# Reordering of the query low-half split on the Vector engine and of the value projection against the last attention-weighting block on TensorE

A Trainium2 kernel in raw Bass, reviewed for correctness before it was run.

## The reference

~~~python
import numpy as np
import jax
import jax.numpy as jnp
def _softmax(x, axis=-1):
    return jax.nn.softmax(x, axis=axis)
def _gelu(x):
    return jax.nn.gelu(x, approximate=True)
def _silu(x):
    return jax.nn.silu(x)
def _sigmoid(x):
    return jax.nn.sigmoid(x)
def _layernorm(x, axis=-1, eps=1e-05):
    m = jnp.mean(x, axis=axis, keepdims=True)
    v = jnp.var(x, axis=axis, keepdims=True)
    return (x - m) / jnp.sqrt(v + eps)
def _scatter_add(tgt, idx, src, axis=0):
    return tgt.at[idx].add(src)
def _segment_sum(src, seg, n):
    return jax.ops.segment_sum(src, seg, n)
kernel_name = 'mk_adaln_attn_ffn_d1_seqx_r8_682e4a'
def setup_inputs(seed: int=0):
    np.random.seed(seed)
    _w = jnp.asarray
    def _rec_inputs():
        import jax
        import jax.numpy as jnp
        _rk = jax.random.key(seed)
        x = -0.000125 + 0.9999 * jax.random.normal(jax.random.fold_in(_rk, 1), (4, 256, 256), jnp.float32)
        _lenS = 256 - jax.random.randint(jax.random.fold_in(_rk, 7), (4,), 0, max(1, 256 // 4) + 1, jnp.int32)
        _lenS2 = 256 - jax.random.randint(jax.random.fold_in(_rk, 8), (4,), 0, max(1, 256 // 4) + 1, jnp.int32)
        fside_BxSxS_0 = -1.52775e-05 + 0.999936 * jax.random.normal(jax.random.fold_in(_rk, 11), (4, 256, 256), jnp.float32)
        cond_512 = -5.03954e-05 + 1.00559 * jax.random.normal(jax.random.fold_in(_rk, 12), (4, 64), jnp.float32)
        return (x, fside_BxSxS_0, cond_512)
    x, fside_BxSxS_0, cond_512 = _rec_inputs()
    def _L0_cond_setup():
        import jax, jax.numpy as jnp
        from jax import lax
        import numpy as np
        B, T, C, TD = (8, 256, 256, 64)
        def _bi_wkv(r, k, v, w, u, time_emb):
            tf = jax.nn.sigmoid(jnp.sum(time_emb, axis=-1))[:, None, None]
            decay = jnp.exp(-jnp.exp(w.astype(jnp.float32)))[None, :] * (0.5 + 0.5 * tf[:, :, 0])
            kf = k.astype(jnp.float32)
            vf = v.astype(jnp.float32)
            ek = jnp.exp(jnp.minimum(kf, 30.0))
            ekv = ek * vf
            def step(carry, x):
                a, b = carry
                ekv_t, ek_t = x
                a = a * decay + ekv_t
                b = b * decay + ek_t
                return ((a, b), (a, b))
            ekv_t = jnp.swapaxes(ekv, 0, 1)
            ek_t = jnp.swapaxes(ek, 0, 1)
            init = (jnp.zeros_like(decay), jnp.zeros_like(decay))
            _, (nf, df) = lax.scan(step, init, (ekv_t, ek_t))
            _, (nb, db) = lax.scan(step, init, (ekv_t, ek_t), reverse=True)
            nf = jnp.swapaxes(nf, 0, 1)
            df = jnp.swapaxes(df, 0, 1)
            nb = jnp.swapaxes(nb, 0, 1)
            db = jnp.swapaxes(db, 0, 1)
            euk = jnp.exp(jnp.minimum(u.astype(jnp.float32)[None, None, :] + kf, 30.0))
            num = nf + nb - ekv + euk * vf
            den = df + db - ek + euk
            base = jax.nn.sigmoid(r.astype(jnp.float32)) * (num / jnp.maximum(den, 1e-08))
            out = base * (0.8 + 0.2 * tf)
            return out.astype(r.dtype)
        key = jax.random.key(seed)
        ks = jax.random.split(key, 6)
        return {'r': jax.random.normal(ks[0], (B, T, C), dtype=jnp.float32), 'k': jax.random.normal(ks[1], (B, T, C), dtype=jnp.float32), 'v': jax.random.normal(ks[2], (B, T, C), dtype=jnp.float32), 'w': jax.random.normal(ks[3], (C,), dtype=jnp.float32), 'u': jax.random.normal(ks[4], (C,), dtype=jnp.float32), 'time_emb': jax.random.normal(ks[5], (B, TD), dtype=jnp.float32)}
    _L0_cond_all = _L0_cond_setup()
    _L0_cond_in = {k: v for k, v in _L0_cond_all.items() if k in ('w', 'u')}
    del _L0_cond_all
    def _L0_attn_setup():
        import jax, jax.numpy as jnp
        import numpy as np
        import math
        D_MODEL = 256
        NUM_HEADS = 16
        HEAD_DIM = D_MODEL // NUM_HEADS
        key = jax.random.key(seed)
        k_x, k_wqkv, k_bqkv, k_wo, k_bo = jax.random.split(key, 5)
        B, S = (2, 256)
        scale = 1.0 / math.sqrt(D_MODEL)
        return {'x': jax.random.normal(k_x, (B, S, D_MODEL), dtype=jnp.float32), 'w_qkv': jax.random.normal(k_wqkv, (3 * D_MODEL, D_MODEL), dtype=jnp.float32) * scale, 'b_qkv': jax.random.normal(k_bqkv, (3 * D_MODEL,), dtype=jnp.float32) * 0.01, 'w_out': jax.random.normal(k_wo, (D_MODEL, D_MODEL), dtype=jnp.float32) * scale, 'b_out': jax.random.normal(k_bo, (D_MODEL,), dtype=jnp.float32) * 0.01}
    _L0_attn_all = _L0_attn_setup()
    _L0_attn_in = {k: v for k, v in _L0_attn_all.items() if k in ('w_qkv', 'b_qkv', 'w_out', 'b_out')}
    del _L0_attn_all
    def _L0_cond2_setup():
        import jax, jax.numpy as jnp
        from jax import lax
        import numpy as np
        B, T, C, TD = (8, 256, 256, 64)
        def _bi_wkv(r, k, v, w, u, time_emb):
            tf = jax.nn.sigmoid(jnp.sum(time_emb, axis=-1))[:, None, None]
            decay = jnp.exp(-jnp.exp(w.astype(jnp.float32)))[None, :] * (0.5 + 0.5 * tf[:, :, 0])
            kf = k.astype(jnp.float32)
            vf = v.astype(jnp.float32)
            ek = jnp.exp(jnp.minimum(kf, 30.0))
            ekv = ek * vf
            def step(carry, x):
                a, b = carry
                ekv_t, ek_t = x
                a = a * decay + ekv_t
                b = b * decay + ek_t
                return ((a, b), (a, b))
            ekv_t = jnp.swapaxes(ekv, 0, 1)
            ek_t = jnp.swapaxes(ek, 0, 1)
            init = (jnp.zeros_like(decay), jnp.zeros_like(decay))
            _, (nf, df) = lax.scan(step, init, (ekv_t, ek_t))
            _, (nb, db) = lax.scan(step, init, (ekv_t, ek_t), reverse=True)
            nf = jnp.swapaxes(nf, 0, 1)
            df = jnp.swapaxes(df, 0, 1)
            nb = jnp.swapaxes(nb, 0, 1)
            db = jnp.swapaxes(db, 0, 1)
            euk = jnp.exp(jnp.minimum(u.astype(jnp.float32)[None, None, :] + kf, 30.0))
            num = nf + nb - ekv + euk * vf
            den = df + db - ek + euk
            base = jax.nn.sigmoid(r.astype(jnp.float32)) * (num / jnp.maximum(den, 1e-08))
            out = base * (0.8 + 0.2 * tf)
            return out.astype(r.dtype)
        key = jax.random.key(seed)
        ks = jax.random.split(key, 6)
        return {'r': jax.random.normal(ks[0], (B, T, C), dtype=jnp.float32), 'k': jax.random.normal(ks[1], (B, T, C), dtype=jnp.float32), 'v': jax.random.normal(ks[2], (B, T, C), dtype=jnp.float32), 'w': jax.random.normal(ks[3], (C,), dtype=jnp.float32), 'u': jax.random.normal(ks[4], (C,), dtype=jnp.float32), 'time_emb': jax.random.normal(ks[5], (B, TD), dtype=jnp.float32)}
    _L0_cond2_all = _L0_cond2_setup()
    _L0_cond2_in = {k: v for k, v in _L0_cond2_all.items() if k in ('w', 'u')}
    del _L0_cond2_all
    def _L0_ffn_setup():
        import jax, jax.numpy as jnp
        import numpy as np
        D_MODEL = 256
        D_EXPERT = 1024
        EPS = 1e-08
        def ternary_quant(w):
            scale = jnp.mean(jnp.abs(w)) + EPS
            q = jnp.clip(jnp.round(w / scale), -1.0, 1.0) * scale
            return w + jax.lax.stop_gradient(q - w)
        key = jax.random.key(seed)
        k_x, k_up, k_gate, k_down = jax.random.split(key, 4)
        std_in = 1.0 / np.sqrt(D_MODEL)
        std_exp = 1.0 / np.sqrt(D_EXPERT)
        return {'x': jax.random.normal(k_x, (4, 256, D_MODEL), dtype=jnp.float32), 'W_up': jax.random.normal(k_up, (D_EXPERT, D_MODEL), dtype=jnp.float32) * std_in, 'W_gate': jax.random.normal(k_gate, (D_EXPERT, D_MODEL), dtype=jnp.float32) * std_in, 'W_down': jax.random.normal(k_down, (D_MODEL, D_EXPERT), dtype=jnp.float32) * std_exp}
    _L0_ffn_all = _L0_ffn_setup()
    _L0_ffn_in = {k: v for k, v in _L0_ffn_all.items() if k in ('W_up', 'W_gate', 'W_down')}
    del _L0_ffn_all
    return {'x': x, 'fside_BxSxS_0': fside_BxSxS_0, 'cond_512': cond_512, 'L0_cond_w': _L0_cond_in['w'], 'L0_cond_u': _L0_cond_in['u'], 'L0_attn_w_qkv': _L0_attn_in['w_qkv'], 'L0_attn_b_qkv': _L0_attn_in['b_qkv'], 'L0_attn_w_out': _L0_attn_in['w_out'], 'L0_attn_b_out': _L0_attn_in['b_out'], 'L0_cond2_w': _L0_cond2_in['w'], 'L0_cond2_u': _L0_cond2_in['u'], 'L0_ffn_W_up': _L0_ffn_in['W_up'], 'L0_ffn_W_gate': _L0_ffn_in['W_gate'], 'L0_ffn_W_down': _L0_ffn_in['W_down']}
def reference(x, fside_BxSxS_0, cond_512, L0_cond_w, L0_cond_u, L0_attn_w_qkv, L0_attn_b_qkv, L0_attn_w_out, L0_attn_b_out, L0_cond2_w, L0_cond2_u, L0_ffn_W_up, L0_ffn_W_gate, L0_ffn_W_down):
    import jax
    import jax.numpy as jnp
    def _L0_cond_ref(r, k, v, w, u, time_emb):
        import jax, jax.numpy as jnp
        from jax import lax
        import numpy as np
        B, T, C, TD = (8, 256, 256, 64)
        def _bi_wkv(r, k, v, w, u, time_emb):
            tf = jax.nn.sigmoid(jnp.sum(time_emb, axis=-1))[:, None, None]
            decay = jnp.exp(-jnp.exp(w.astype(jnp.float32)))[None, :] * (0.5 + 0.5 * tf[:, :, 0])
            kf = k.astype(jnp.float32)
            vf = v.astype(jnp.float32)
            ek = jnp.exp(jnp.minimum(kf, 30.0))
            ekv = ek * vf
            def step(carry, x):
                a, b = carry
                ekv_t, ek_t = x
                a = a * decay + ekv_t
                b = b * decay + ek_t
                return ((a, b), (a, b))
            ekv_t = jnp.swapaxes(ekv, 0, 1)
            ek_t = jnp.swapaxes(ek, 0, 1)
            init = (jnp.zeros_like(decay), jnp.zeros_like(decay))
            _, (nf, df) = lax.scan(step, init, (ekv_t, ek_t))
            _, (nb, db) = lax.scan(step, init, (ekv_t, ek_t), reverse=True)
            nf = jnp.swapaxes(nf, 0, 1)
            df = jnp.swapaxes(df, 0, 1)
            nb = jnp.swapaxes(nb, 0, 1)
            db = jnp.swapaxes(db, 0, 1)
            euk = jnp.exp(jnp.minimum(u.astype(jnp.float32)[None, None, :] + kf, 30.0))
            num = nf + nb - ekv + euk * vf
            den = df + db - ek + euk
            base = jax.nn.sigmoid(r.astype(jnp.float32)) * (num / jnp.maximum(den, 1e-08))
            out = base * (0.8 + 0.2 * tf)
            return out.astype(r.dtype)
        return _bi_wkv(r, k, v, w, u, time_emb)
    def _L0_attn_ref(x, w_qkv, b_qkv, w_out, b_out):
        import jax, jax.numpy as jnp
        import numpy as np
        import math
        D_MODEL = 256
        NUM_HEADS = 16
        HEAD_DIM = D_MODEL // NUM_HEADS
        B, S, D = x.shape
        H, Hd = (NUM_HEADS, HEAD_DIM)
        qkv = jnp.einsum('bsd,ed->bse', x, w_qkv) + b_qkv
        qkv = qkv.reshape(B, S, 3, H, Hd)
        q = jnp.transpose(qkv[:, :, 0], (0, 2, 1, 3))
        k = jnp.transpose(qkv[:, :, 1], (0, 2, 1, 3))
        v = jnp.transpose(qkv[:, :, 2], (0, 2, 1, 3))
        scores = jnp.einsum('bhqd,bhkd->bhqk', q, k) / math.sqrt(Hd)
        causal = jnp.triu(jnp.full((S, S), -jnp.inf, dtype=scores.dtype), k=1)
        scores = scores + causal[None, None]
        attn = jax.nn.softmax(scores, axis=-1)
        out = jnp.einsum('bhqk,bhkd->bhqd', attn, v)
        out = jnp.transpose(out, (0, 2, 1, 3)).reshape(B, S, D)
        return jnp.einsum('bsd,ed->bse', out, w_out) + b_out
    def _L0_cond2_ref(r, k, v, w, u, time_emb):
        import jax, jax.numpy as jnp
        from jax import lax
        import numpy as np
        B, T, C, TD = (8, 256, 256, 64)
        def _bi_wkv(r, k, v, w, u, time_emb):
            tf = jax.nn.sigmoid(jnp.sum(time_emb, axis=-1))[:, None, None]
            decay = jnp.exp(-jnp.exp(w.astype(jnp.float32)))[None, :] * (0.5 + 0.5 * tf[:, :, 0])
            kf = k.astype(jnp.float32)
            vf = v.astype(jnp.float32)
            ek = jnp.exp(jnp.minimum(kf, 30.0))
            ekv = ek * vf
            def step(carry, x):
                a, b = carry
                ekv_t, ek_t = x
                a = a * decay + ekv_t
                b = b * decay + ek_t
                return ((a, b), (a, b))
            ekv_t = jnp.swapaxes(ekv, 0, 1)
            ek_t = jnp.swapaxes(ek, 0, 1)
            init = (jnp.zeros_like(decay), jnp.zeros_like(decay))
            _, (nf, df) = lax.scan(step, init, (ekv_t, ek_t))
            _, (nb, db) = lax.scan(step, init, (ekv_t, ek_t), reverse=True)
            nf = jnp.swapaxes(nf, 0, 1)
            df = jnp.swapaxes(df, 0, 1)
            nb = jnp.swapaxes(nb, 0, 1)
            db = jnp.swapaxes(db, 0, 1)
            euk = jnp.exp(jnp.minimum(u.astype(jnp.float32)[None, None, :] + kf, 30.0))
            num = nf + nb - ekv + euk * vf
            den = df + db - ek + euk
            base = jax.nn.sigmoid(r.astype(jnp.float32)) * (num / jnp.maximum(den, 1e-08))
            out = base * (0.8 + 0.2 * tf)
            return out.astype(r.dtype)
        return _bi_wkv(r, k, v, w, u, time_emb)
    def _L0_ffn_ref(x, W_up, W_gate, W_down):
        import jax, jax.numpy as jnp
        import numpy as np
        D_MODEL = 256
        D_EXPERT = 1024
        EPS = 1e-08
        def ternary_quant(w):
            scale = jnp.mean(jnp.abs(w)) + EPS
            q = jnp.clip(jnp.round(w / scale), -1.0, 1.0) * scale
            return w + jax.lax.stop_gradient(q - w)
        wu = ternary_quant(W_up)
        wg = ternary_quant(W_gate)
        wd = ternary_quant(W_down)
        up = jnp.einsum('bsd,ed->bse', x, wu)
        gate = jnp.einsum('bsd,ed->bse', x, wg)
        hidden = jax.nn.silu(up) * gate
        return jnp.einsum('bse,de->bsd', hidden, wd)
    x = x + _L0_attn_ref(_L0_cond_ref(x, fside_BxSxS_0, fside_BxSxS_0, L0_cond_w, L0_cond_u, cond_512), L0_attn_w_qkv, L0_attn_b_qkv, L0_attn_w_out, L0_attn_b_out)
    x = x + _L0_ffn_ref(_L0_cond2_ref(x, fside_BxSxS_0, fside_BxSxS_0, L0_cond2_w, L0_cond2_u, cond_512), L0_ffn_W_up, L0_ffn_W_gate, L0_ffn_W_down)
    return x
_drawn_inputs = setup_inputs
def setup_inputs(seed=0):
    import zlib
    import numpy as np
    out = dict(_drawn_inputs(seed))
    spreads = {}
    factors = {'cond_512': 131.992,
     'L0_attn_b_qkv': 5.011,
     'L0_attn_b_out': 6.105,
     'L0_cond2_w': 2.97,
     'L0_cond2_u': 8.0}
    for name, (base, spread) in spreads.items():
        noise = np.random.default_rng([zlib.crc32(name.encode()), seed]).standard_normal(out[name].shape)
        drawn = base * np.exp(spread * noise) if base else spread * noise
        out[name] = jnp.asarray(drawn.astype(out[name].dtype))
    for name, factor in factors.items():
        out[name] = (out[name] * factor).astype(out[name].dtype)
    return out
~~~

## The kernel before

This version passed the check below.

Parts that the change does not touch are left out, as marked.

~~~python
from contextlib import ExitStack
import concourse.bass as bass
from concourse import mybir
from concourse.alu_op_type import AluOpType as ALU
ACT = mybir.ActivationFunctionType
AX = mybir.AxisListType
F32 = mybir.dt.float32
F16 = mybir.dt.float16
BF16 = mybir.dt.bfloat16
P = 128
B, T, C = 4, 256, 256
TD = 64
H, HD = 16, 16
E = 1024
CT = C // P
QT = T // P
ET = E // P
EG = 2
NG = ET // EG
CW = CT * T
HP = H // 2
NJ = HP // CT
NT = 6
RING = 3
HI_ACT = (0, 2, 3, 5)
LO_POOL = (1, 3)
SOFTMAX_SCALE = HD ** -0.5
CLAMP = 30.0
DEN_MIN = 1e-8
QUANT_EPS = 1e-8
X_SCALE = 16.0
ROUND = 1.5 * 2 ** 23
MASKED = -1e30
STACK = 64
ROW_MAX = STACK - 1
HALF_ONES = 0x3C003C00
V_W, V_U, V_BQ, V_BK, V_BO, V_COLS = 0, 4, 8, 10, 12, 14
def build(nc, x_d, k_d, cond_d, vec_d, bv_d, wqkv_d, wo_d, wup_d, wgate_d, wdown_d, out_d):
    with ExitStack() as ctx:
        def sb(name, shape, dt=F32):
            return ctx.enter_context(nc.sbuf_tensor(name, shape, dt))
        def sem(name):
            return ctx.enter_context(nc.semaphore(name))
# ... lines 44 to 102 left out
        wide = [ctx.enter_context(nc.psum_tensor(f"wide{i}", [P, 2, 512], F32)) for i in range(2)]
        attn_ps = ctx.enter_context(nc.psum_tensor("attn_ps", [P, QT, 512], F32))
        acc_ps = ctx.enter_context(nc.psum_tensor("acc_ps", [P, CT, T], F32))
        turn_ps = ctx.enter_context(nc.psum_tensor("turn_ps", [P, CT, T], F32))
# ... lines 107 to 148 left out
        HI_DVE = tuple(j for j in range(NT) if j not in HI_ACT)
        LO_DVE = tuple(j for j in range(NT) if j not in LO_POOL)
# ... lines 151 to 164 left out
        SPREAD = ((0, 0), (1, 0), (0, 1))
# ... lines 166 to 201 left out
        def _(pool):
# ... lines 203 to 262 left out
            for b in range(B):
                more = b + 1 < B
                if more:
                    pool.wait_ge(ex_exp, b + 2)
                    scan_input(b + 1)
                    differences(b + 1, 0)
                    extra_products(b + 1, 0)
                if more:
                    add_extra(0, b + 1)
                if more and b:
                    sums(0, b + 1)
                    gate_first(b + 1)
                if more:
                    differences(b + 1, 1)
                    extra_products(b + 1, 1)
# ... lines 278 to 283 left out
                for j in LO_POOL:
                    low_probs(b, j)
                if more:
                    add_extra(1, b + 1)
                    sums(1, b + 1)
        @block.scalar
        def _(act):
# ... lines 291 to 373 left out
            def scale_weights(i):
                act.wait_ge(inv_done, 1)
                nc.scalar.activation(w_raw[i][:, :], w_raw[i][:, :], ACT.Copy,
                                     scale=w_inv[:, i:i + 1], bias=ROUND).then_inc(scaled_done, 1)
            def step(b, ffn=True, more=True):
                if ffn and more:
                    exp_wkv(b + 1)
                if ffn:
                    turned_heads(b - 1)
                    first_reciprocal(1, b)
                    sigmoid_x1(b - 1)
                if more and ffn:
                    first_reciprocal(0, b + 1)
                if ffn:
# ... lines 388 to 399 left out
                for j in range(NT):
# ... lines 401 to 406 left out
                    if not ffn and j == 0:
                        first_reciprocal(0, b + 1)
                    if more and j == (3 if ffn else 5):
                        high_halves(b + 1, 1)
                if more:
                    high_halves(b + 1, 0)
            exp_wkv(1)
# ... lines 414 to 417 left out
            with act.Fori(1, B - 1) as b:
                step(b)
            step(B - 1, more=False)
            turned_heads(B - 1)
            sigmoid_x1(B - 1)
# ... lines 423 to 426 left out
        def _(dve):
# ... lines 428 to 455 left out
                    for ct in range(CT):
                        scan(c, b, half, ct, backward)
            def sums(c, b):
                dve.wait_ge(fwd_extra[c], b + 1)
                dve.wait_ge(bwd_done[c], 4 * b + 4)
                nc.vector.tensor_tensor(bwd[c][:, :, :], bwd[c][:, :, :], fwd[c][:, :, :],
                                        ALU.add).then_inc(sum_done[c], 1)
            def bound_denominator(c, b):
                dve.wait_ge(sum_done[c], b + 1)
                nc.vector.tensor_scalar(bwd[c][:, 1, :], bwd[c][:, 1, :], DEN_MIN, None,
                                        ALU.max).then_inc(den_done[c], 1)
            def divide(c, b, stages=(0, 1, 2)):
                if 0 in stages:
                    dve.wait_ge(rec_done[c], b + 1)
                    nc.vector.tensor_tensor(err[c][:, :], bwd[c][:, 1, :], rec[c][:, :],
                                            ALU.mult).then_inc(err_done[c], 1)
                if 1 in stages:
                    dve.wait_ge(err_done[c], b + 1)
                    nc.vector.scalar_tensor_tensor(err[c][:, :], err[c][:, :], 2.0, rec[c][:, :],
                                                   ALU.subtract, ALU.mult).then_inc(recn_done[c], 1)
                if 2 in stages:
                    dve.wait_ge(recn_done[c], b + 1)
                    if c == 0:
                        dve.wait_ge(numsig_done, b + 1)
                        if after_first(b):
                            dve.wait_ge(v_proj_done, b)
                    out, done = (flat(wkv1[:, :, :]), wkv1_done) if c == 0 else (wkv2[:, b, :], wkv2_done)
                    nc.vector.scalar_tensor_tensor(out, bwd[c][:, 0, :], gain[:, c, b, :], err[c][:, :],
                                                   ALU.mult, ALU.mult).then_inc(done, 1)
            def low_halves(b, side):
                bias, bank = ((V_BQ, acc_ps), (V_BK, turn_ps))[side]
                dve.wait_ge(hi_done[side], b + 1)
                if after_first(b):
                    dve.wait_ge(stack_in, 32 * len(SPREAD) * b)
                for ct in range(CT):
                    lo = nc.vector.scalar_tensor_tensor(
                        halves[:, side, 1, ct, :], bank[:, ct, :], vec[:, bias + ct:bias + ct + 1],
                        halves[:, side, 0, ct, :], ALU.add, ALU.subtract)
                lo.then_inc(lo_done[side], 1)
            def values(b):
                dve.wait_ge(v_proj_done, b + 1)
                bias = bv_b[:, :].rearrange("p (h d) -> p h d", h=H)
                for kt in range(QT):
                    src = wide[1][:, 0, kt * C:(kt + 1) * C].rearrange("p (h d) -> p h d", h=H)
                    nc.vector.tensor_tensor(v_sb[:, kt], src, bias, ALU.add).then_inc(vsum_done, 1)
                dve.wait_ge(vsum_done, 2 * b + 2)
                if after_first(b):
                    dve.wait_ge(av_done, b)
                    dve.wait_ge(v_done, b)
                nc.vector.tensor_copy(v_hi[:, :, :, 0:HD], v_sb[:, :, :, :]).then_inc(vhi_done, 1)
            def maxima(b, j):
                if j == 0 and after_first(b):
                    dve.wait_ge(max_turned, b)
                dve.wait_ge(score_done, NT * b + j + 1)
                if j < 2:
                    qt, pair0, per = 0, 4 * j, 4
                else:
                    qt, pair0, per = 1, 2 * (j - 2), 2
                out = row_max[:, qt, :].rearrange("p (a q) -> p a q", a=2)[:, :, pair0:pair0 + per]
                src = wide[j % 2][:, :, :].rearrange("p a (q k) -> p a q k", q=per)
                nc.vector.tensor_reduce(out, src, AX.X, ALU.max).then_inc(max_done, 1)
            def high_probs(b, j):
                dve.wait_ge(prob_done, NT * b + j + 1)
                nc.vector.tensor_copy(probs_hi[:, j, :], probs[:, j % RING, :]).then_inc(probhi_dve, 1)
            def low_probs(b, j):
                high_ready(dve, b, j)
                nc.vector.tensor_tensor(probs_lo[:, j, :], probs[:, j % RING, :], probs_hi[:, j, :],
                                        ALU.subtract).then_inc(problo_dve, 1)
            def normalize(b):
                dve.wait_ge(av_done, b + 1)
                dve.wait_ge(heads_turned, b)
                got = attn_ps[:, :, 0:H * (HD + 1)].rearrange("p q (h e) -> p q h e", h=H)
                nc.vector.reciprocal(row_rec[:, :, :], got[:, :, :, HD]).then_inc(rowrec_done, 1)
                dve.wait_ge(rowrec_done, b + 1)
                nc.vector.tensor_tensor(heads[:, :, :, :], got[:, :, :, 0:HD],
                                        row_rec[:, :, :].unsqueeze(3).broadcast_to([P, QT, H, HD]),
                                        ALU.mult).then_inc(heads_done, 1)
            def residual(b):
                dve.wait_ge(proj_done, b + 1)
                for ct in range(CT):
                    nc.vector.scalar_tensor_tensor(x_t[:, b, ct, :], acc_ps[:, ct, :],
                                                   vec[:, V_BO + ct:V_BO + ct + 1], x_t[:, b, ct, :],
                                                   ALU.add, ALU.add).then_inc(x1_done, 1)
            def ffn_input(b):
                x2 = sig_x1[:, :].rearrange("p (c t) -> p c t", c=CT)
                dve.wait_ge(sigx1_done, b + 1)
                nc.vector.tensor_tensor(sig_x1[:, :], wkv2[:, b, :], sig_x1[:, :], ALU.mult).then_inc(x2_done, 1)
                dve.wait_ge(x2_done, b + 1)
                dve.wait_ge(ug_done, NG * b)
                nc.vector.tensor_copy(x2_hi[:, :, :], x2).then_inc(x2hi_done, 1)
                dve.wait_ge(x2hi_done, b + 1)
                nc.vector.tensor_tensor(x2_lo[:, :, :], x2, x2_hi[:, :, :],
                                        ALU.subtract).then_inc(x2lo_done, 1)
            def gate(b, e):
                dve.wait_ge(silu_done, ET * b + e + 1)
                g = e // EG
                if g >= 2 and e % EG == 0:
                    dve.wait_ge(hidlo_done, NG * b + g - 1)
                nc.vector.tensor_tensor(hid[:, g % 2, e % EG], silu[:, e % 2], attn_ps[:, e % 2, T:2 * T],
                                        ALU.mult).then_inc(hid_done, 1)
            def finish(b):
                dve.wait_ge(down_done, NG * (b + 1))
                nc.vector.scalar_tensor_tensor(flat(x_t[:, b]), flat(acc_ps[:, :, :]), out_scale[:, 0:1],
                                               flat(x_t[:, b]), ALU.mult, ALU.add).then_inc(y_done, 1)
            dve.wait_ge(k_in0, 16)
            dve.wait_ge(small_in, 32)
            exponents(0, 1)
            nc.vector.tensor_reduce(tsum[:, :], cond_b[:, :, :], AX.X, ALU.add).then_inc(tsum_done, 1)
            dve.wait_ge(expt_done, 1)
            nc.vector.tensor_scalar(exp_t[:, :], exp_t[:, :], 1.0, None, ALU.add).then_inc(tfsum_done, 1)
            dve.wait_ge(tfsum_done, 1)
            nc.vector.reciprocal(tf[:, :], exp_t[:, :]).then_inc(tf_done, 1)
            dve.wait_ge(tf_done, 1)
            nc.vector.tensor_scalar(half_tf[:, :], tf[:, :], 0.5, 0.5, ALU.mult, ALU.add).then_inc(half_done, 1)
            nc.vector.tensor_scalar(gain[:, 0, :, 0], tf[:, :], -0.2, -0.8, ALU.mult, ALU.add).then_inc(gain_done, 1)
            nc.vector.tensor_scalar(gain[:, 1, :, 0], tf[:, :], -0.2 * X_SCALE, -0.8 * X_SCALE,
                                    ALU.mult, ALU.add).then_inc(gain_done, 1)
            dve.wait_ge(half_done, 1)
            dve.wait_ge(decayw_done, 1)
            for i in range(4):
                nc.vector.tensor_scalar(decay[:, i, :, 0], half_tf[:, :], decay_w[:, i:i + 1], None,
                                        ALU.mult).then_inc(decay_done, 1)
            scan_input(0)
            dve.wait_ge(decay_done, 4)
            dve.wait_ge(gain_done, 2)
            scans(0, 0, False)
            scans(0, 0, True)
            sums(0, 0)
            bound_denominator(0, 0)
            divide(0, 0)
            scans(1, 0, False)
            scans(1, 0, True)
            sums(1, 0)
            bound_denominator(1, 0)
            low_halves(0, 1)
            low_halves(0, 0)
            dve.wait_ge(bv_in, 16)
            dve.wait_ge(k_in, 16)
            dve.wait_ge(x_in0, 16)
            dve.wait_ge(ex_exp, 1)
            exponents(1, B)
            values(0)
            for j in range(NT):
                maxima(0, j)
            dve.wait_ge(abs_total, 1)
            nc.vector.tensor_scalar(w_scale[:, :], acc_ps[:, 0, 0:3], 1.0 / (C * E), QUANT_EPS,
                                    ALU.mult, ALU.add).then_inc(scale_done, 1)
            dve.wait_ge(scale_done, 1)
            nc.vector.reciprocal(w_inv[:, :], w_scale[:, :]).then_inc(inv_done, 1)
            nc.vector.tensor_scalar(up_scale[:, :], w_scale[:, 0:1], 1.0 / X_SCALE, None,
                                    ALU.mult).then_inc(scale_done, 1)
            nc.vector.tensor_tensor(gd_scale[:, :], w_scale[:, 1:2], w_scale[:, 2:3], ALU.mult).then_inc(scale_done, 1)
            dve.wait_ge(scale_done, 3)
            nc.vector.tensor_scalar(out_scale[:, :], gd_scale[:, :], 1.0 / X_SCALE, None,
                                    ALU.mult).then_inc(scale_done, 1)
            dve.wait_ge(scale_done, 4)
            def round_weights(i):
                dve.wait_ge(scaled_done, i + 1)
                nc.vector.tensor_scalar(w_tern[i][:, :], w_raw[i][:, :], -ROUND, 1.0,
                                        ALU.add, ALU.min).then_inc(round_done, 1)
                dve.wait_ge(round_done, i + 1)
                nc.vector.tensor_scalar(w_tern[i][:, :], w_tern[i][:, :], -1.0, None, ALU.max).then_inc(tern_done, 1)
            def step(b, ffn=True, more=True):
                if ffn:
                    normalize(b - 1)
                    values(b)
                    bound_denominator(1, b)
                if more:
                    scans(0, b + 1, False)
                    scans(0, b + 1, True)
                if ffn:
                    residual(b - 1)
                    maxima(b, 0)
                    maxima(b, 1)
                if ffn and more:
                    bound_denominator(0, b + 1)
                if ffn:
                    ffn_input(b - 1)
                    maxima(b, 2)
                    maxima(b, 3)
                    gate(b - 1, 0)
                    maxima(b, 4)
                    gate(b - 1, 1)
                    maxima(b, 5)
                    gate(b - 1, 2)
                for stage in range(3):
                    if ffn and more:
                        divide(0, b + 1, (stage,))
                    if ffn:
                        gate(b - 1, stage + 3)
                if ffn:
                    divide(1, b, (0, 1))
                    gate(b - 1, 6)
                    gate(b - 1, 7)
                    divide(1, b, (2,))
                else:
                    divide(1, b)
                    sums(0, b + 1)
                    bound_denominator(0, b + 1)
                for j in range(NT):
                    if j in HI_DVE:
                        high_probs(b, j)
                    if j in LO_DVE:
                        low_probs(b, j)
                    if not ffn and j in (0, 2, 3):
                        round_weights(max(j - 1, 0))
                    if j == 0 and ffn:
                        finish(b - 1)
                    if j == 1 and not ffn:
                        divide(0, b + 1)
                    if j == 1 and more:
                        scans(1, b + 1, False)
                    if j == 2 and more:
                        scans(1, b + 1, True)
                    if j == 4 and more and ffn:
                        low_halves(b + 1, 1)
                if not ffn:
                    low_halves(b + 1, 1)
                if more:
                    low_halves(b + 1, 0)
            step(0, ffn=False)
            dve.wait_ge(x_in, 16)
            with dve.Fori(1, B - 1) as b:
                step(b)
            step(B - 1, more=False)
            normalize(B - 1)
            residual(B - 1)
            ffn_input(B - 1)
            for g in range(NG):
                for e in range(EG):
                    gate(B - 1, EG * g + e)
                dve.wait_ge(hid_done, ET * (B - 1) + EG * (g + 1))
                if g >= 2:
                    dve.wait_ge(down_done, NG * (B - 1) + g - 1)
                nc.vector.tensor_copy(hid_hi[:, g % 2], hid[:, g % 2]).then_inc(hidhi_done, 1)
                dve.wait_ge(hidhi_done, NG * (B - 1) + g + 1)
                nc.vector.tensor_tensor(hid_lo[:, g % 2], hid[:, g % 2], hid_hi[:, g % 2],
                                        ALU.subtract).then_inc(hidlo_done, 1)
            finish(B - 1)
        @block.tensor
        def _(pe):
            def queries_or_keys(b, side):
                bank = (acc_ps, turn_ps)[side]
                if side == 1:
                    pe.wait_ge(wkv1_done, b + 1)
                if side == 0 and (not isinstance(b, int) or b > 1):
                    pe.wait_ge(y_done, b - 1)
                if side == 1 and after_first(b):
                    pe.wait_ge(neg_done, b)
                for et in range(CT):
                    for dt in range(CT):
                        at = side * C + et * P
                        mm = nc.tensor.matmul(bank[:, et, :], wqkv[:, dt, at:at + P],
                                              wkv1[:, dt, :], start=(et == 0 and dt == 0),
                                              stop=(dt == CT - 1), skip_group_check=True)
                mm.then_inc(qk_done[side], 1)
            def values(b):
                if after_first(b):
                    pe.wait_ge(prob_done, NT * b)
                for kt in range(QT):
                    for dt in range(CT):
                        mm = nc.tensor.matmul(wide[1][:, 0, kt * C:(kt + 1) * C], wkv1[:, dt, kt * P:(kt + 1) * P],
                                              wqkv[:, dt, 2 * C:3 * C], start=(kt == 0 and dt == 0),
                                              stop=(dt == CT - 1), skip_group_check=True)
                mm.then_inc(v_proj_done, 1)
            def keep_busy(n, bank=attn_ps[:, 1, :]):
                for _ in range(n):
                    nc.tensor.matmul(bank, identity_b[:, :],
                                     mask_kq[:, :].unsqueeze(1).broadcast_to([P, 4, P]), start=True, stop=True)
            def up_gate(b, e):
                if e == 0:
                    pe.wait_ge(x2hi_done, b + 1)
                    pe.wait_ge(x2lo_done, b + 1)
                if e >= 2:
                    pe.wait_ge(hid_done, ET * b + e - 1)
                for w in range(2):
                    for dt in range(CT):
                        for x, half in enumerate((x2_hi, x2_lo)):
                            at = dt * E + e * P
                            mm = nc.tensor.matmul(attn_ps[:, e % 2, w * T:(w + 1) * T],
                                                  w_tern[w][:, at:at + P], half[:, dt, :],
                                                  start=(w == 0 and dt == 0 and x == 0),
                                                  stop=(dt == CT - 1 and x == 1), skip_group_check=True)
                mm.then_inc(ug_done, 1)
            def down(b, g):
                pe.wait_ge(hidhi_done, NG * b + g + 1)
                pe.wait_ge(hidlo_done, NG * b + g + 1)
                for e in range(EG):
                    for dt in range(CT):
                        for half in (hid_hi, hid_lo):
                            at = (EG * g + e) * C + dt * P
                            first = g == 0 and e == 0 and dt == 0 and half is hid_hi
                            mm = nc.tensor.matmul(acc_ps[:, dt, :], w_tern[2][:, at:at + P],
                                                  half[:, g % 2, e, :], start=first,
                                                  stop=(g == NG - 1 and e == EG - 1 and half is hid_lo),
                                                  skip_group_check=True)
                mm.then_inc(down_done, 1)
            def rows(side, a, pair, n, lo, hi):
                return stack[STACK * a:STACK * a + n, side, pair, lo:hi]
            def scores(b, j):
                if j == 0:
                    pe.wait_ge(stack_in, 32 * len(SPREAD) * (b + 1))
                if j == 1:
                    pe.wait_ge(vsum_done, 2 * (b + 1))
                if j >= 2:
                    pe.wait_ge(max_done, NT * b + j - 1)
                pair0, per, width = (4 * j, 4, P) if j < 2 else (2 * (j - 2), 2, T)
                q0 = 0 if j < 2 else P
                tile = wide[j % 2][:, :, :].rearrange("p a (q k) -> p a q k", q=per)
                for a in range(2):
                    nc.tensor.matmul(tile[:, a, :, width - P:width], identity_b[:, :],
                                     mask_qk[:, :].unsqueeze(1).broadcast_to([P, per, P]),
                                     start=True, stop=False, skip_group_check=True)
                for i in range(per):
                    for a in range(2):
                        mm = nc.tensor.matmul(tile[:, a, i, :], rows(0, a, pair0 + i, ROW_MAX, q0, q0 + P),
                                              rows(1, a, pair0 + i, ROW_MAX, 0, width),
                                              start=False, stop=True, skip_group_check=True)
                mm.then_inc(score_done, 1)
            def turn_maxima(b):
                pe.wait_ge(max_done, NT * b + NT)
                for qt in range(QT):
                    mm = nc.tensor.transpose(turn_ps[0:H, 0, qt * P:(qt + 1) * P], row_max[:, qt, :],
                                             identity[:, :])
                mm.then_inc(max_turned, 1)
            def score_t(b, j):
                pair0, per, k0, width = (2 * j, 2, 0, T) if j < 4 else (4 * (j - 4), 4, P, P)
                if j == 0:
                    pe.wait_ge(max_row_in, 16 * (b + 1))
                if j >= 2:
                    pe.wait_ge(prob_done, NT * b + j - 1)
                tile = wide[j % 2][:, :, :].rearrange("p a (s q) -> p a s q", s=per)
                for a in range(2):
                    nc.tensor.matmul(tile[:, a, :, 0:P], identity_b[:, :],
                                     mask_kq[:, :].unsqueeze(1).broadcast_to([P, per, P]),
                                     start=True, stop=False, skip_group_check=True)
                for i in range(per):
                    for a in range(2):
                        mm = nc.tensor.matmul(tile[:, a, i, :],
                                              rows(1, a, pair0 + i, STACK, k0, k0 + P),
                                              rows(0, a, pair0 + i, STACK, T - width, T),
                                              start=False, stop=True, skip_group_check=True)
                mm.then_inc(score_t_done, 1)
            def weigh(b, j):
                if j == 0:
                    pe.wait_ge(v_done, b + 1)
                    if after_first(b):
                        pe.wait_ge(hid_done, ET * b)
                high_ready(pe, b, j)
                low_ready(pe, b, j)
                pair0, per = (2 * j, 2) if j < 4 else (4 * (j - 4), 4)
                kt = 0 if j < 4 else 1
                hi, lo = (t[:, j, :].rearrange("p (a s q) -> p a s q", a=2, s=per)
                          for t in (probs_hi, probs_lo))
                for i in range(2 * per):
                    h = 2 * pair0 + i
                    for qt in ((0, 1) if j < 4 else (1,)):
                        q0 = qt * P if j < 4 else 0
                        at = h * (HD + 1)
                        for p, v, n in ((hi, v_hi, HD + 1), (hi, v_lo, HD), (lo, v_hi, HD + 1)):
                            mm = nc.tensor.matmul(attn_ps[:, qt, at:at + n], p[:, i % 2, i // 2, q0:q0 + P],
                                                  v[:, kt, h, :], start=(j == 0 and h == 0 and p is hi and v is v_hi),
                                                  stop=(p is lo and (qt == 0 or j >= 4)), skip_group_check=True)
                if j == NT - 4:
                    mm.then_inc(stack_free, 1)
                if j == NT - 1:
                    mm.then_inc(av_done, 1)
            def turn_heads(b):
                pe.wait_ge(heads_done, b + 1)
                pe.wait_ge(neg_done, b + 1)
                for qt in range(QT):
                    for ct in range(CT):
                        src = heads[:, qt, ct * 8:(ct + 1) * 8, :].rearrange("p h d -> p (h d)")
                        mm = nc.tensor.transpose(turn_ps[:, ct, qt * P:(qt + 1) * P], src, identity[:, :])
                mm.then_inc(heads_turned, 1)
            def project(b):
                pe.wait_ge(heads_t_done, b + 1)
                if after_first(b):
                    pe.wait_ge(y_done, b)
                for et in range(CT):
                    for dt in range(CT):
                        mm = nc.tensor.matmul(acc_ps[:, et, :], wo[:, dt, et * P:(et + 1) * P], heads_t[:, dt, :],
                                              start=(et == 0 and dt == 0), stop=(dt == CT - 1),
                                              skip_group_check=True)
                mm.then_inc(proj_done, 1)
            pe.wait_ge(wqkv_in, 16)
            pe.wait_ge(ident_made, 1)
            pe.wait_ge(bwd_done[0], 4)
            for _ in range(20):
                nc.tensor.matmul(wide[0][:, 0, 0:P], ones[:, :], ones[:, :], start=True, stop=True)
            queries_or_keys(0, 1)
            queries_or_keys(0, 0)
            values(0)
            pe.wait_ge(ident_made, 3)
            pe.wait_ge(masks_made, 2)
            keep_busy(0)
            for j in range(NT):
                scores(0, j)
            turn_maxima(0)
            keep_busy(0)
            pe.wait_ge(abs_done, 3)
            nc.tensor.matmul(acc_ps[:, 0, 0:3], ones[:, :], abs_sum[:, :], start=True, stop=True).then_inc(abs_total, 1)
            pe.wait_ge(v_ones, 1)
            def step(b, ffn=True, more=True):
                if ffn:
                    turn_heads(b - 1)
                    keep_busy(4)
                    project(b - 1)
                    for j in range(4):
                        scores(b, j)
                    keep_busy(3)
                    up_gate(b - 1, 0)
                    scores(b, 4)
                    up_gate(b - 1, 1)
                    scores(b, 5)
                    up_gate(b - 1, 2)
                    turn_maxima(b)
                    for e in range(3, ET):
                        up_gate(b - 1, e)
                        if e in (5, 7):
                            down(b - 1, e // EG - 2)
                score_t(b, 0)
                score_t(b, 1)
                if ffn:
                    down(b - 1, 2)
                    down(b - 1, 3)
                score_t(b, 2)
                if more and ffn:
                    queries_or_keys(b + 1, 1)
                score_t(b, 3)
                weigh(b, 0)
                score_t(b, 4)
                weigh(b, 1)
                score_t(b, 5)
                if not ffn:
                    queries_or_keys(b + 1, 1)
                if more:
                    queries_or_keys(b + 1, 0)
                weigh(b, 2)
                weigh(b, 3)
                weigh(b, 4)
                weigh(b, 5)
                if more:
                    values(b + 1)
            step(0, ffn=False)
            pe.wait_ge(wo_in, 16)
            pe.wait_ge(tern_done, 3)
            with pe.Fori(1, B - 1) as b:
                step(b)
            step(B - 1, more=False)
            keep_busy(5, wide[1][:, 1, :])
            turn_heads(B - 1)
            keep_busy(4)
            project(B - 1)
            keep_busy(12)
            for e in range(ET):
                up_gate(B - 1, e)
                if e in (5, 7):
                    down(B - 1, e // EG - 2)
            down(B - 1, NG - 2)
            down(B - 1, NG - 1)
def kernel(x, fside_BxSxS_0, cond_512, L0_cond_w, L0_cond_u, L0_attn_w_qkv, L0_attn_b_qkv, L0_attn_w_out,
           L0_attn_b_out, L0_cond2_w, L0_cond2_u, L0_ffn_W_up, L0_ffn_W_gate, L0_ffn_W_down):
    import numpy as np
    import concourse.bacc as bacc
    from concourse.bass_utils import run_bass_kernel_spmd
    def tiles_first(a):
        a = np.asarray(a)
        return np.ascontiguousarray(a.reshape(a.shape[0] // P, P, -1).transpose(1, 0, 2))
    def tokens(a):
        return np.ascontiguousarray(np.asarray(a).reshape(B, T, CT, P).transpose(3, 0, 2, 1))
    ct, a, i, j = np.meshgrid(np.arange(CT), np.arange(2), np.arange(HD), np.arange(NJ), indexing="ij")
    order = ((2 * CT * j + 2 * ct + a) * HD + i).reshape(-1)
    order = np.concatenate([order, C + order, 2 * C + np.arange(C)])
    bias = np.asarray(L0_attn_b_qkv)[order].reshape(3, C)
    vectors = np.stack([np.asarray(v) for v in (L0_cond_w, L0_cond2_w, L0_cond_u, L0_cond2_u,
                                                bias[0], bias[1], L0_attn_b_out)])
    arrays = {
        "x_d": tokens(x),
        "k_d": tokens(fside_BxSxS_0),
        "cond_d": np.ascontiguousarray(np.asarray(cond_512)),
        "vec_d": np.ascontiguousarray(vectors.reshape(V_COLS, P).T),
        "bv_d": np.ascontiguousarray(bias[2]),
        "wqkv_d": tiles_first(np.asarray(L0_attn_w_qkv)[order].T),
        "wo_d": tiles_first(np.asarray(L0_attn_w_out).T),
        "wup_d": tiles_first(np.asarray(L0_ffn_W_up).T).reshape(P, -1),
        "wgate_d": tiles_first(np.asarray(L0_ffn_W_gate).T).reshape(P, -1),
        "wdown_d": tiles_first(np.asarray(L0_ffn_W_down).T).reshape(P, -1),
    }
    nc = bacc.Bacc("TRN2", target_bir_lowering=False, num_devices=1)
    aps = [nc.dram_tensor(n, a.shape, mybir.dt.from_np(a.dtype), kind="ExternalInput").ap()
           for n, a in arrays.items()]
    out = nc.dram_tensor("out_d", (P, B, CT, T), F32, kind="ExternalOutput").ap()
    build(nc, *aps, out)
    r = run_bass_kernel_spmd(nc, [arrays], core_ids=[0])
    y = r.results[0]["out_d"]
    return np.ascontiguousarray(np.asarray(y).transpose(1, 3, 2, 0).reshape(B, T, C))
~~~

## The change

The change shortens the hand-over from one batch to the next. On the Vector engine the low half of the next batch's queries is computed just after the softmax normalisation of the previous batch instead of at the end of the previous step, so `normalize` and the TensorE transposes that depend on it start sooner. On TensorE the value projection for the next batch is issued before `weigh(b, 5)`, so that it fills the time in which the last probability halves are being prepared.

~~~diff
--- before.py
+++ after.py
@@ -617,8 +617,9 @@
                 nc.vector.tensor_scalar(w_tern[i][:, :], w_tern[i][:, :], -1.0, None, ALU.max).then_inc(tern_done, 1)
             def step(b, ffn=True, more=True):
                 if ffn:
                     normalize(b - 1)
+                    low_halves(b, 0)
                     values(b)
                     bound_denominator(1, b)
                 if more:
                     scans(0, b + 1, False)
@@ -670,10 +671,8 @@
                     if j == 4 and more and ffn:
                         low_halves(b + 1, 1)
                 if not ffn:
                     low_halves(b + 1, 1)
-                if more:
-                    low_halves(b + 1, 0)
             step(0, ffn=False)
             dve.wait_ge(x_in, 16)
             with dve.Fori(1, B - 1) as b:
                 step(b)
@@ -893,11 +892,11 @@
                     queries_or_keys(b + 1, 0)
                 weigh(b, 2)
                 weigh(b, 3)
                 weigh(b, 4)
-                weigh(b, 5)
                 if more:
                     values(b + 1)
+                weigh(b, 5)
             step(0, ffn=False)
             pe.wait_ge(wo_in, 16)
             pe.wait_ge(tern_done, 3)
             with pe.Fori(1, B - 1) as b:
~~~

## The check

The check is the build for the chip, then a run in the instruction-level simulator with its race detector on. The run must end, and the outputs must be finite and agree with the reference within bounds. The ways it can end:

A. it passes
B. a data race: two accesses to the same memory (SBUF, PSUM or DRAM) that nothing orders, a PSUM bank conflict among them
C. a semaphore race: a wait that different increments can meet, or an increment or clear that is not ordered with a wait and can change what the wait sees
D. deadlock or hang: instructions wait on each other for ever, whether the build finds the cycle, the simulator stops, or the run times out
E. NaN or inf turns up in an output or on the way
F. wrong values: finite, but they differ from the reference by more than the check allows
G. a read of memory that was never written or still holds another tile's data, or an access out of bounds
H. the build refuses the kernel: no space, an operand or instruction that the hardware rules do not allow, or a check of the builder such as low-precision accumulation
I. the chip stops the program with an error

## The review, before the run

**Least trusted: `acc_ps` between `low_halves(b, 0)` and `project(b - 1)`.** `acc_ps` is `[P, 2, 256]` fp32, one 2 KiB bank, shared by queries, output projection and FFN accumulation.

`queries_or_keys(b, 0)` writes it in PE `step(b - 1)`. ACT `high_halves(b, 0)` reads it at the end of its step. DVE `low_halves(b, 0)` reads both column blocks. PE `project(b - 1)` in `step(b)` then overwrites it, with `start=(et == 0 and dt == 0)`.

`project(b - 1)` waits only for `heads_t_done >= b` and `y_done >= b - 1`. The `y_done` count comes from `finish(b - 2)` in the earlier step and says nothing about this read.

Before the change the other wait covered it. DVE ran `low_halves(b, 0)`, then `normalize(b - 1)` with `heads_done`, then PE `turn_heads`, ACT `turned_heads`, `heads_t_done` and `project`. The read came ahead of `heads_done` in DVE order.

Now `normalize(b - 1)` raises `heads_done` first and `low_halves(b, 0)` follows. Take b = 1:
- DVE raises `heads_done` to 1 and starts two PSUM reads of `acc_ps`.
- PE passes `turn_heads(0)`, ACT raises `heads_t_done` to 1, and PE runs `keep_busy(4)` and `project(0)` into `acc_ps`.
- The read signals only `lo_done[0]`, which feeds the stack copies. PE sees that chain at `stack_in` in `scores(1, 0)`, after `project(0)`.
- `vsum_done`, from the later `values(1)`, is first awaited in `scores(1, 1)`, also after `project(0)`.

No visible chain leads from the read to the write. The ACT high-half read is still covered, because `high_halves(b, 0)` precedes `turned_heads(b - 1)` in ACT order.

The body of `turned_heads` is left out, but the old version needed no wait on `lo_done` there. `exp_wkv(b + 1)`, ahead of it in ACT order, should need nothing later than the scans of batch b, which precede `normalize(b - 1)`.

In time the read probably ends first. It is two 256-column operations, while PE has four transposes, an ACT copy and four 512-column matmuls before `project`. Values may therefore come out right, but latency is not order. The Trainium skill's page on PSUM treats TensorE writing and VectorE reading one bank and quadrant without a semaphore as a collision.

**Deadlock.** `normalize(b - 1)` needs `av_done >= b`, which does not need the low query half of b. `low_halves(b, 0)` needs `hi_done[0] >= b + 1`, from the end of ACT's previous step, and `stack_in >= 96*b`, already reached. `scores(b, 0)` comes after `project(b - 1)` on PE. No cycle.

**`values(b + 1)` before `weigh(b, 5)`.** It waits for `prob_done >= 6(b + 1)`. Probability 5 needs `score_t(b, 5)`, already issued, and ring slot 2, released by the half splits of j = 2 rather than by `weigh(b, 5)`. `wide[1]` was drained by that same exponential. Safe.

**`v_sb`, `v_hi`, `v_lo`.** DVE `values(b + 1)` follows `normalize(b)`, which waits for `av_done >= b + 1`, still raised by the last `weigh`. Safe.

**`wkv1`.** `divide(0, b)` waits for `v_proj_done >= b`, so the reader has finished. Safe.

**`attn_ps`.** `weigh(b, 5)` still precedes the next step's `turn_heads`, whose `heads_done` wait protects `keep_busy`. Accumulation starts only at `j == 0`, so the swap clears nothing in it. Safe.

**Counts.** `low_halves(·, 0)` ran for b+1 = 1, 2, 3 and now runs for b = 1, 2, 3 plus the prologue's 0. `lo_done[0]` totals 4 either way. Safe.

**`halves`.** The high half is guarded by `hi_done`; reuse of the low half is guarded by `stack_in`. Safe.

**Shapes, dtypes, numerics.** Instructions and operands are unchanged, so a build refusal or an uninitialised read is unlikely.

Chances: A 7%, B 85%, C 1%, D 3%, E 0.5%, F 2%, G 0.5%, H 0.5%, I 0.5%.

Forecast: B.

## The result

The version failed with a data race.

~~~text
PsumBankConflict: PSUM bank conflict (core 0): PE WRITE(acc_ps) and the earlier DVE READ(acc_ps) both use PSUM bank 6, partitions 0-31, and nothing orders them: the earlier instruction is DVE instruction #104 and engine PE is only synchronized with DVE instructions through #102. Two engines may not access one 2048-byte PSUM bank within the same 32-partition quadrant at the same time, reads included and whether or not their bytes overlap (here partitions 0-127 on DVE and 0-127 on PE): the bank is one single-ported RAM per partition and the hardware does not arbitrate. On trn2 the NEFF runs to completion and NRT reports TRAINIUM_NC_ERROR_TYPE_PSUM_COLLISION (NRT_EXEC_COMPLETED_WITH_ERR, code 1004), a colliding read can return corrupted data and a colliding Activation or DVE write is mostly dropped; measured for every pairing of a PE write, an Activation read or write and a DVE read or write in one block, clean across quadrants and across banks. Order the two with a semaphore wait, or put them on different banks. (neuron-cc's scheduler fences such pairs, in a pass concourse does not run; Tile serializes the accesses to each PSUM bank.)
Prior Instruction I-793 : DVE TensorScalarPtr out=[dt.float16@halves_set+768:[[2048, 128], [1, 256]]] in=[dt.float32@acc_ps_set+256:[[512, 128], [1, 256]], dt.float32@vec_set+9:[[14, 128], [1, 1]], dt.float16@halves_set+256:[[2048, 128], [1, 256]]] op0=AluOpType.add reverse0=False op1=AluOpType.subtract reverse1=False apply_transpose=False is_tensor_scalar_addr=False is_scalar_tensor_tensor=True is_tensor_tensor_scan=False negate_second_output=False  update:S[lo_done_q]++1
Current Instruction I-1473 :  PE Matmult wait:S[y_done]>=R[PE_tmp_1470] out=[dt.float32@acc_ps_set:[[512, 128], [1, 256]]] in=[dt.float32@heads_t_set:[[512, 128], [1, 256]], dt.float32@wo_set:[[512, 128], [1, 128]]] start_tensor_calc=True stop_tensor_calc=False tile_size=(128, 128) tile_position=(0, 0) 
~~~

## The repair

A later version passed the same check. Against the failing version:

~~~diff
--- before.py
+++ after.py
@@ -612,19 +612,18 @@
             def round_weights(i):
                 dve.wait_ge(scaled_done, i + 1)
                 nc.vector.tensor_scalar(w_tern[i][:, :], w_raw[i][:, :], -ROUND, 1.0,
                                         ALU.add, ALU.min).then_inc(round_done, 1)
                 dve.wait_ge(round_done, i + 1)
                 nc.vector.tensor_scalar(w_tern[i][:, :], w_tern[i][:, :], -1.0, None, ALU.max).then_inc(tern_done, 1)
             def step(b, ffn=True, more=True):
                 if ffn:
                     normalize(b - 1)
-                    low_halves(b, 0)
                     values(b)
                     bound_denominator(1, b)
                 if more:
                     scans(0, b + 1, False)
                     scans(0, b + 1, True)
                 if ffn:
                     residual(b - 1)
                     maxima(b, 0)
                     maxima(b, 1)
@@ -666,18 +665,20 @@
                         divide(0, b + 1)
                     if j == 1 and more:
                         scans(1, b + 1, False)
                     if j == 2 and more:
                         scans(1, b + 1, True)
                     if j == 4 and more and ffn:
                         low_halves(b + 1, 1)
                 if not ffn:
                     low_halves(b + 1, 1)
+                if more:
+                    low_halves(b + 1, 0)
             step(0, ffn=False)
             dve.wait_ge(x_in, 16)
             with dve.Fori(1, B - 1) as b:
                 step(b)
             step(B - 1, more=False)
             normalize(B - 1)
             residual(B - 1)
             ffn_input(B - 1)
             for g in range(NG):
@@ -871,37 +872,38 @@
                     turn_maxima(b)
                     for e in range(3, ET):
                         up_gate(b - 1, e)
                         if e in (5, 7):
                             down(b - 1, e // EG - 2)
                 score_t(b, 0)
                 score_t(b, 1)
                 if ffn:
                     down(b - 1, 2)
+                score_t(b, 2)
+                if ffn:
                     down(b - 1, 3)
-                score_t(b, 2)
                 if more and ffn:
                     queries_or_keys(b + 1, 1)
                 score_t(b, 3)
                 weigh(b, 0)
                 score_t(b, 4)
                 weigh(b, 1)
                 score_t(b, 5)
                 if not ffn:
                     queries_or_keys(b + 1, 1)
                 if more:
                     queries_or_keys(b + 1, 0)
                 weigh(b, 2)
                 weigh(b, 3)
                 weigh(b, 4)
+                weigh(b, 5)
                 if more:
                     values(b + 1)
-                weigh(b, 5)
             step(0, ffn=False)
             pe.wait_ge(wo_in, 16)
             pe.wait_ge(tern_done, 3)
             with pe.Fori(1, B - 1) as b:
                 step(b)
             step(B - 1, more=False)
             keep_busy(5, wide[1][:, 1, :])
             turn_heads(B - 1)
             keep_busy(4)
~~~

## Which parts matter

Each of these was run through the same check:

- the repair without its part at lines 880 to 881 (from `down(b - 1, 3)`) of the failing version: passed the check
- the repair without its part at lines 896 to 898 (from `if more:`) of the failing version: passed the check
- only the part of the repair at lines 621 to 621 (from `low_halves(b, 0)`) of the failing version: deadlocked ("DeadlockException: Deadlock detected! / simulate(): machine quiescent with 35 timeline(s) still parked — deadlock: /   core 0 I-1472: parked on DeviceAcquire { device: Engine { engine: PE, component: WAIT_STAGE }, role: OTHER, parts: DeviceParts { mask: 65535, mode: 0 } }")
- only the part of the repair at lines 675 to 675 (from `step(0, ffn=False)`) of the failing version: failed with a data race ("RaceCondition: Single-core race (core 0) / WRITE(halves) without proper synchronization with prior op READ(halves) that updates stack_in to 192, but this WRITE only waited on stack_in >= 96. The prior op is SDMA packets on HWDGE queue of SP (qSPDynamicHW) engines 0,1,2,3,4,5,6,7,8,9,10,11,12,13,14,15 (#24 on engine 0). / Prior Instruction I-80 :  SP DMACopy wait:S[lo_done_q]>=R[SP_SP___fori_65_i_snap_68] out=[dt.float16@stack_set+4096:[[16384, 32], [512, 4], [1, 512]]] in=[dt.float16@halves_set+512:[[2048, 128], [1, 1], [1, 512]]] queue=qSPDynamicHW mode")
- the repair without its part at lines 621 to 621 (from `low_halves(b, 0)`) of the failing version: failed with a data race ("RaceCondition: Single-core race (core 0) / WRITE(halves) without proper synchronization with prior op READ(halves) that updates stack_in to 192, but this WRITE only waited on stack_in >= 96. The prior op is SDMA packets on HWDGE queue of SP (qSPDynamicHW) engines 0,1,2,3,4,5,6,7,8,9,10,11,12,13,14,15 (#24 on engine 0). / Prior Instruction I-80 :  SP DMACopy wait:S[lo_done_q]>=R[SP_SP___fori_65_i_snap_68] out=[dt.float16@stack_set+4096:[[16384, 32], [512, 4], [1, 512]]] in=[dt.float16@halves_set+512:[[2048, 128], [1, 1], [1, 512]]] queue=qSPDynamicHW mode")
- the repair without its part at lines 675 to 675 (from `step(0, ffn=False)`) of the failing version: deadlocked ("DeadlockException: Deadlock detected! / simulate(): machine quiescent with 35 timeline(s) still parked — deadlock: /   core 0 I-1472: parked on DeviceAcquire { device: Engine { engine: PE, component: WAIT_STAGE }, role: OTHER, parts: DeviceParts { mask: 65535, mode: 0 } }")

## Why

**The fault.** The bank is `acc_ps`, `[P, CT, T]` fp32: 2 × 256 × 4 = 2048 bytes per partition, one bank. Counting the declarations, `wide` takes banks 0 to 3, `attn_ps` 4 and 5, and `acc_ps` 6, as the message says.

`queries_or_keys(b, 0)` leaves the queries there, `low_halves(b, 0)` reads them on the Vector engine, and `project(b - 1)` overwrites them on TensorE. `project(b - 1)` waits for `heads_t_done` and `y_done`, and neither is raised by that read. The only cover was code order on the Vector engine: `low_halves(b + 1, 0)` ended one step, and the `normalize` opening the next raised `heads_done` after it. The chain `heads_done`, `turn_heads`, `heads_t_done`, `project` then carried the read along.

The failing version puts `low_halves(b, 0)` after `normalize(b - 1)`, so `heads_done` is raised before the read. The message fits:

- The prior instruction is the `scalar_tensor_tensor` on `acc_ps_set+256`, the `ct == 1` half, updating `lo_done_q`. It is DVE #104.
- PE knows the Vector engine only through #102. With `ct == 0` at #103, #102 is the `ALU.mult` of `normalize` that raises `heads_done`.
- The current instruction reads `heads_t_set` and `wo_set` and waits on `y_done`. It is the first matmul of `project`.

**What removes it.** Two parts of the repair do, and neither can be left out of it: deleting `low_halves(b, 0)` after `normalize(b - 1)`, and restoring `low_halves(b + 1, 0)` at the end of the step. This cures the fault, because the read again precedes the instruction that raises `heads_done`. It also gives up the earlier start of `normalize`.

The partial runs agree:

- Deleting alone leaves only the prologue's `low_halves(0, 0)`, so `lo_done[0]` stops at 1. The SP copies shown waiting on `lo_done_q` cannot go on. On PE, `project(b - 1)` comes before `scores(b, 0)`, which needs `stack_in` at 96(b + 1). That count never arrives, and the run deadlocks. The repair without the restored line ends the same way.
- Restoring alone makes each batch after the first be split twice. The second write waits for `stack_in >= 96`, which is 32 × 3 × b with b = 1, while the copy reading batch 1's halves belongs to the count of 192. The race on `halves` follows. The repair without the deletion gives the same message.

**What does not matter.** The `weigh(b, 5)` and `values(b + 1)` order can stay as in the failing version: the repair without that part passed. The moved `score_t(b, 2)` is also not needed: the repair without it passed.

**Another repair, not run.** The new order could be kept by a PE wait on `lo_done[0] >= b + 1` before `project(b - 1)` inside `step`. It must not go into the `project(B - 1)` of the tail, where a fifth increment never comes.

**Not settled.** The two Vector-engine lines alone, without either PE part, were not run. The message does not give the loop trip. Which PE instruction is I-1472 in the deadlocks is not shown.

## On a chip

The Trainium skill's page on PSUM says the hardware does not arbitrate a TensorE write against a VectorE read in one bank and quadrant: the run ends with `PSUM_COLLISION`, status 1004, and the read can return wrong data. A collision needs the two to overlap in time, and a read that came after the write would take the projection's numbers for queries. Here the transposes, an ACT step and `keep_busy(4)` stand between `heads_done` and `project`, so the read may usually finish first. No run on a chip is shown, and nothing in the code makes that delay a guarantee.

## The review in hindsight

The review was right, and named the same pair of accesses as the tool. The deciding step was to ask which semaphore had carried the old read to the overwriting matmul: "The read came ahead of `heads_done` in DVE order", followed by "Now `normalize(b - 1)` raises `heads_done` first and `low_halves(b, 0)` follows."

It also ruled out the other carriers one by one. `y_done` comes from an earlier `finish`, `lo_done[0]` reaches PE through `stack_in` in `scores(b, 0)`, and PE first awaits `vsum_done` in `scores(b, 1)`, both after `project(b - 1)`. It also kept likely timing apart from order, so the expectation that the read ends first did not turn into a forecast of a pass.

Its judgement that the move of `values(b + 1)` before `weigh(b, 5)` is safe is borne out by the repair that kept that move and passed. No real flaw shows.

## What to carry to other kernels

When an instruction moves past one that raises a semaphore, list everything the old position let that semaphore vouch for, reads of a shared PSUM bank included. For each bank with several users, find a wait on the next writer that is met only after the last reader. If the reader's cover was only its place in its engine's order, and the next writer has no other wait that is met only after the moved read, moving it past the signal calls for new cover, such as a new wait or different banks; without that, leave it where it was. When a call moves between loop steps, remove the old call and add the new one together: here one alone starved the copies, and the other rewrote a buffer without a wait for its last reader.
